# A change to a kernel

A Trainium2 kernel in Tile for eight cores. Each change is traced through the code before it is run; then its result is given, and at the end why.

## The inputs

From the reference program:

~~~python
kernel_name = 'mk_sandwich_d1_jaxref_r4_cc52a4'
_drawn_inputs = setup_float32
def setup_float32(seed: int=0):
    np.random.seed(seed)
    _w = jnp.asarray
    def _L0_attn_setup():
        import jax, jax.numpy as jnp
        import numpy as np
        import math
        D_MODEL = 256
        NUM_HEADS = 16
        key = jax.random.key(0)
        k1, k2, k3 = jax.random.split(key, 3)
        B, S = (2, 512)
        x = jax.random.normal(k1, (B, S, D_MODEL), dtype=jnp.float32)
        W_kqv = jax.random.normal(k2, (D_MODEL, 3 * D_MODEL), dtype=jnp.float32) * (1.0 / math.sqrt(D_MODEL))
        m = jax.random.normal(k3, (NUM_HEADS, 1, 1), dtype=jnp.float32)
        return {'x': x, 'W_kqv': W_kqv, 'm': m}
    _L0_attn_in = _L0_attn_setup()
    def _L0_ffn_setup():
        import jax, jax.numpy as jnp
        import numpy as np
        D_IN, D_HID = (256, 1024)
        def _ternary(key, shape):
            return jax.random.randint(key, shape, -1, 2).astype(jnp.float32)
        def _tlin(x, w, s):
            return jnp.einsum('bsi,oi->bso', x, w) * s
        key = jax.random.key(0)
        ks = jax.random.split(key, 12)
        inv = lambda fan: 1.0 / np.sqrt(fan).astype(np.float32)
        return {'x': jax.random.normal(ks[0], (4, 512, D_IN), dtype=jnp.float32), 'w1_w': _ternary(ks[1], (D_HID, D_IN)), 'w1_s': jax.random.uniform(ks[2], (D_HID,), dtype=jnp.float32) * inv(D_IN), 'w2_w': _ternary(ks[3], (D_HID, D_IN)), 'w2_s': jax.random.uniform(ks[4], (D_HID,), dtype=jnp.float32) * inv(D_IN), 'h1_w': _ternary(ks[5], (D_HID, D_HID)), 'h1_s': jax.random.uniform(ks[6], (D_HID,), dtype=jnp.float32) * inv(D_HID), 'h2_w': _ternary(ks[7], (D_HID, D_HID)), 'h2_s': jax.random.uniform(ks[8], (D_HID,), dtype=jnp.float32) * inv(D_HID), 'w3_w': _ternary(ks[9], (D_IN, D_HID)), 'w3_s': jax.random.uniform(ks[10], (D_IN,), dtype=jnp.float32) * inv(D_HID)}
    _L0_ffn_in = _L0_ffn_setup()
    _d = {'L0_attn_x': _L0_attn_in['x'], 'L0_attn_W_kqv': _L0_attn_in['W_kqv'], 'L0_attn_m': _L0_attn_in['m'], 'L0_ffn_w1_w': _L0_ffn_in['w1_w'], 'L0_ffn_w1_s': _L0_ffn_in['w1_s'], 'L0_ffn_w2_w': _L0_ffn_in['w2_w'], 'L0_ffn_w2_s': _L0_ffn_in['w2_s'], 'L0_ffn_h1_w': _L0_ffn_in['h1_w'], 'L0_ffn_h1_s': _L0_ffn_in['h1_s'], 'L0_ffn_h2_w': _L0_ffn_in['h2_w'], 'L0_ffn_h2_s': _L0_ffn_in['h2_s'], 'L0_ffn_w3_w': _L0_ffn_in['w3_w'], 'L0_ffn_w3_s': _L0_ffn_in['w3_s']}
    _x0 = _d['L0_attn_x']
    _d['L0_attn_x'] = jax.random.normal(jax.random.fold_in(jax.random.key(0), 1), (2, 2048, 256), dtype=_x0.dtype)
    del _x0
    return _d
def setup_float32(seed=0):
    import zlib
    import numpy as np
    out = dict(_drawn_inputs(seed))
    spreads = {}
    factors = {}
    for name, (base, spread) in spreads.items():
        noise = np.random.default_rng([zlib.crc32(name.encode()), seed]).standard_normal(out[name].shape)
        drawn = base * np.exp(spread * noise) if base else spread * noise
        out[name] = jnp.asarray(drawn.astype(out[name].dtype))
    for name, factor in factors.items():
        out[name] = (out[name] * factor).astype(out[name].dtype)
    return out
def setup_inputs():
    return {k: jnp.asarray(v).astype(jnp.bfloat16) for k, v in setup_float32(0).items()}
~~~

## The kernel

This version passes the check below.

~~~python
import contextlib
import numpy as np
import ml_dtypes
import concourse.bass as bass
from concourse import mybir
BF = mybir.dt.bfloat16
F32 = mybir.dt.float32
I32 = mybir.dt.int32
ALU = mybir.AluOpType
ACT = mybir.ActivationFunctionType
EPS = 1e-5
S = 2048
D = 256
H = 16
HID = 1024
NT = 4
def input_shard_spec():
    return {"L0_attn_x": ("core_a", None, None)}
def _tables():
    bf = ml_dtypes.bfloat16
    aug_k = np.zeros((128, 512), np.float32)
    n = np.arange(512)
    for a in range(4):
        aug_k[32 * a + 16] = n % 128
        aug_k[32 * a + 17] = n - n % 128
        aug_k[32 * a + 20] = 1.0
    aug_q = np.zeros((4, 128, 512), np.float32)
    strip = np.zeros((4, 128, 32), np.float32)
    for i in range(4):
        q = 4 * n + i
        for a in range(4):
            aug_q[i, 32 * a + 18] = q % 128
            aug_q[i, 32 * a + 19] = q - q % 128
        k_l = np.arange(128)[:, None]
        r = np.arange(32)[None, :]
        strip[i] = np.where(k_l <= 4 * r + i, 0.0, -1.0e30)
    sel = np.zeros((128, 3), np.float32)
    for a in range(4):
        sel[32 * a + 16 : 32 * a + 18, 0] = 1.0
        sel[32 * a + 18 : 32 * a + 20, 1] = 1.0
        sel[32 * a + 17, 2] = 1.0
    ident = np.eye(128, dtype=np.float32)
    return aug_k.astype(bf), aug_q.astype(bf), strip.astype(bf), sel, ident.astype(bf)
def kernel(tc, ins, outs):
    nc = tc.nc
    aug_k_np, aug_q_np, strip_np, sel_np, ident_np = _tables()
    aug_k_d = nc.inline_tensor(aug_k_np, name="aug_k_d")
    aug_q_d = nc.inline_tensor(aug_q_np, name="aug_q_d")
    strip_d = nc.inline_tensor(strip_np, name="strip_d")
    sel_d = nc.inline_tensor(sel_np, name="sel_d")
    ident_d = nc.inline_tensor(ident_np, name="ident_d")
    x = ins["L0_attn_x"]
    w_kqv = ins["L0_attn_W_kqv"]
    m_in = ins["L0_attn_m"]
    out = outs[0]
    groups = [list(range(8))]
    pid_a = nc.scalar.partition_id() % 4
    pid_p = nc.gpsimd.partition_id() % 4
    PE = mybir.EngineType.PE
    AC = mybir.EngineType.Activation
    with contextlib.ExitStack() as st:
        const = st.enter_context(tc.sbuf_pool(name="const", bufs=1))
        stat = st.enter_context(tc.sbuf_pool(name="stat", bufs=6))
        work = st.enter_context(tc.sbuf_pool(name="work", bufs=2))
        ppool = st.enter_context(tc.sbuf_pool(name="ppool", bufs=2))
        ps_s = st.enter_context(tc.psum_pool(name="ps_s", bufs=1))
        ps_o = st.enter_context(tc.psum_pool(name="ps_o", bufs=1))
        ps_m = st.enter_context(tc.psum_pool(name="ps_m", bufs=2))
        xk = [const.tile([128, 4, D], BF, name=f"xk{n}") for n in range(4)]
        xq = const.tile([128, NT, D], BF, name="xq")
        wsb = const.tile([128, 2, 3 * D], BF, name="wsb")
        ident = const.tile([128, 128], BF, name="ident")
        aug_k = const.tile([128, 512], BF, name="aug_k")
        aug_q = const.tile([128, 512], BF, name="aug_q")
        strip = const.tile([128, 32], BF, name="strip")
        sel = const.tile([128, 3], F32, name="sel")
        mt = const.tile([128, 4], BF, name="mt")
        def load_xk(n):
            nc.sync.dma_start(
                out=xk[n][:], in_=x[0, 512 * n : 512 * (n + 1), :].rearrange("(j p) d -> p j d", p=128)
            )
        load_xk(0)
        xq_src = x[0].rearrange("(t r i) d -> i r t d", t=NT, r=128, i=4)
        nc.scalar.dma_start(out=xq[:], in_=xq_src[bass.ds(pid_a, 1)].rearrange("o r t d -> (o r) t d"))
        nc.sync.dma_start(out=wsb[:], in_=w_kqv[:, :].rearrange("(c p) n -> p c n", p=128))
        nc.sync.dma_start(out=ident[:], in_=ident_d[:, :])
        nc.gpsimd.dma_start(out=sel[:], in_=sel_d[:, :])
        nc.vector.memset(mt[:], 0.0)
        m_v = m_in[:, :, :].rearrange("(g a) b c -> a (b c) g", a=4)
        for a in range(4):
            nc.gpsimd.dma_start(out=mt[32 * a + 16 : 32 * a + 20, :], in_=m_v[a].broadcast_to([4, 4]))
        nc.gpsimd.dma_start(out=aug_q[:], in_=aug_q_d[bass.ds(pid_p, 1)].rearrange("o p n -> (o p) n"))
        nc.gpsimd.dma_start(out=strip[:], in_=strip_d[bass.ds(pid_p, 1)].rearrange("o p n -> (o p) n"))
        nc.sync.dma_start(out=aug_k[:], in_=aug_k_d[:, :])
        load_xk(1)
        def load_t(name, rows, cols):
            w = ins[name]
            t_ = const.tile([128, cols // 128, rows], BF, name=name + "_T")
            nc.sync.dma_start_transpose(out=t_[:], in_=w[:, :])
            return t_
        def load_s(name, rows):
            sb = const.tile([128, rows], BF, name=name + "_b")
            nc.gpsimd.dma_start(out=sb[:], in_=ins[name][:].unsqueeze(0).broadcast_to([128, rows]))
            return sb
        h1t = load_t("L0_ffn_h1_w", HID, HID)
        load_xk(2)
        load_xk(3)
        w1t = load_t("L0_ffn_w1_w", HID, D)
        w2t = load_t("L0_ffn_w2_w", HID, D)
        h2t = load_t("L0_ffn_h2_w", HID, HID)
        w3t = load_t("L0_ffn_w3_w", D, HID)
        s_h1 = load_s("L0_ffn_h1_s", HID)
        s_w1 = load_s("L0_ffn_w1_s", HID)
        s_w2 = load_s("L0_ffn_w2_s", HID)
        s_h2 = load_s("L0_ffn_h2_s", HID)
        s_w3 = load_s("L0_ffn_w3_s", D)
        def fold_scale(eng, wt, sb, chunks):
            for c in range(chunks):
                eng.tensor_tensor(out=wt[:, c, :], in0=wt[:, c, :], in1=sb[:], op=ALU.mult)
        neg_half = const.tile([128, 4], F32, name="neg_half")
        nc.gpsimd.memset(neg_half[:], -0.5)
        kcol = const.tile([128, 4, 4], F32, name="kcol")
        qcol = const.tile([128, 4], F32, name="qcol")
        cneg = const.tile([128, 4], F32, name="cneg")
        wkp = const.tile([128, 2, H, 32], BF, name="wkp")
        wqp = const.tile([128, 2, H, 32], BF, name="wqp")
        va = const.tile([128, 16, H, 17], BF, name="va")
        nc.vector.memset(wkp[:], 0.0)
        nc.vector.memset(wqp[:], 0.0)
        nc.gpsimd.memset(va[:, :, :, 16:17], 1.0)
        pdiag = {}
        for n in (3, 2):
            for b in range(2):
                t_ = const.tile([128, n, 4, 128], BF, name=f"pdiag{n}_{b}")
                nc.gpsimd.memset(t_[:], 0.0)
                pdiag[n, b] = t_
        for c in range(2):
            nc.vector.tensor_copy(
                out=wkp[:, c, :, 0:16], in_=wsb[:, c, 0:256].rearrange("p (h e) -> p h e", e=16)
            )
            nc.vector.tensor_scalar(
                out=wqp[:, c, :, 0:16], in0=wsb[:, c, 256:512].rearrange("p (h e) -> p h e", e=16),
                scalar1=1.0 / 16.0, scalar2=None, op0=ALU.mult,
            )
        nc.vector.tensor_scalar(out=qcol[:], in0=mt[:], scalar1=sel[:, 0:1], scalar2=None, op0=ALU.mult)
        nc.vector.tensor_scalar(out=cneg[:], in0=mt[:], scalar1=0.0, scalar2=-1.0, op0=ALU.max, op1=ALU.mult)
        nc.vector.tensor_scalar(out=cneg[:], in0=cneg[:], scalar1=sel[:, 1:2], scalar2=None, op0=ALU.mult)
        for n in range(4):
            nc.vector.scalar_tensor_tensor(
                out=kcol[:, n, :], in0=sel[:, 2:3].broadcast_to([128, 4]), scalar=512.0 * n, in1=cneg[:],
                op0=ALU.mult, op1=ALU.add,
            )
        def rstd_of(mv, n):
            r = stat.tile([128, 4], F32, name="rstd")
            nc.vector.tensor_scalar(out=r[:, 0:n], in0=mv, scalar1=EPS, scalar2=None, op0=ALU.add)
            nc.gpsimd.tensor_tensor(out=r[:, 0:n], in0=r[:, 0:n], in1=neg_half[:, 0:n], op=ALU.pow)
            return r
        def normalize(src, name, eng):
            mv = stat.tile([128, 4, 2], F32, name="mv")
            for j in range(4):
                bs = stat.tile([128, 6], F32, name="bs")
                nc.vector.bn_stats(out=bs[:], in_=src[:, j, :])
                nc.vector.bn_aggr(out=mv[:, j, :], in_=bs[:])
            r = rstd_of(mv[:, :, 1], 4)
            xh = const.tile([128, 4, D], BF, name=name)
            for j in range(4):
                eng.tensor_scalar(
                    out=xh[:, j, :], in0=src[:, j, :], scalar1=mv[:, j, 0:1], scalar2=r[:, j : j + 1],
                    op0=ALU.subtract, op1=ALU.mult,
                )
            return xh
        def transposed(xh, name, copy):
            pst = ps_m.tile([128, 2, 512], BF, name="ps")
            for j in range(4):
                for c in range(2):
                    nc.tensor.transpose(
                        pst[:, c, 128 * j : 128 * (j + 1)], xh[:, j, 128 * c : 128 * (c + 1)], ident[:]
                    )
            xt = const.tile([128, 2, 512], BF, name=name)
            copy(out=xt[:], in_=pst[:])
            return xt
        ka, qa = {}, {}
        def project_strips(w, xt, g, out, col, aug):
            ps = ps_m.tile([128, 512], F32, name="ps")
            for c in range(2):
                nc.tensor.matmul(
                    ps[:], lhsT=w[:, c, 4 * g : 4 * g + 4, :], rhs=xt[:, c, :], start=(c == 0), stop=(c == 1)
                )
            nc.vector.scalar_tensor_tensor(
                out=out, in0=ps[:], scalar=col, in1=aug[:], op0=ALU.add, op1=ALU.add
            )
        def chunk_pieces(n, xh):
            hold = {}
            def tr():
                hold["xt"] = transposed(xh, f"xt{n}", nc.vector.tensor_copy)
                ka[n] = const.tile([128, 4, 512], BF, name=f"ka{n}")
            def k_piece(g):
                project_strips(wkp, hold["xt"], g, ka[n][:, g, :], kcol[:, n, g : g + 1], aug_k)
            def v_piece(jj):
                ps = ps_m.tile([128, 2, D], F32, name="ps")
                for u in range(2):
                    j = 2 * jj + u
                    for c in range(2):
                        nc.tensor.matmul(
                            ps[:, u, :], lhsT=hold["xt"][:, c, 128 * j : 128 * (j + 1)], rhs=wsb[:, c, 512:768],
                            start=(c == 0), stop=(c == 1),
                        )
                return lambda: nc.scalar.copy(
                    out=va[:, 4 * n + 2 * jj : 4 * n + 2 * jj + 2, :, 0:16],
                    in_=ps[:].rearrange("p u (h e) -> p u h e", e=16),
                )
            out = [(0.6, tr)]
            out += [(0.55, lambda g=g: k_piece(g)) for g in range(4)]
            out += [(0.55, lambda jj=jj: v_piece(jj)) for jj in range(2)]
            return out
        banks = []
        for t in range(NT):
            for s in range(t + 1):
                for h in range(H):
                    banks.append((t, s, h))
        units = []
        p_ = 0
        while p_ < len(banks):
            n = 3 if len(units) % 2 == 0 else 2
            units.append(banks[p_ : p_ + n])
            p_ += n
        NU = len(units)
        sps, pts, otile, attn = {}, {}, {}, {}
        def emit_qk(u):
            n = 3 if u % 2 == 0 else 2
            ps = ps_s.tile([128, n, 512], F32, name=f"s{n}")
            sps[u] = ps
            for kk in range(4):
                for b, (t, s, h) in enumerate(units[u]):
                    g, a = h // 4, h % 4
                    lo = 32 * kk if s == t else 0
                    nc.tensor.matmul(
                        ps[:, b, 128 * kk + lo : 128 * kk + 128],
                        lhsT=ka[s][32 * a : 32 * a + 21, g, 128 * kk : 128 * kk + 128],
                        rhs=qa[g][32 * a : 32 * a + 21, 128 * t + lo : 128 * t + 128],
                        start=True, stop=True,
                    )
        def strided(base, dims):
            return bass.AP(tensor=base.tensor, offset=base.offset, ap=[base.ap[0]] + dims)
        def emit_exp(u):
            n = 3 if u % 2 == 0 else 2
            ps = sps.pop(u)
            diag = [b for b, (t, s, h) in enumerate(units[u]) if s == t]
            full = [b for b, (t, s, h) in enumerate(units[u]) if s != t]
            src = {}
            if diag:
                d0, d1 = diag[0], diag[-1] + 1
                nd = d1 - d0
                base = ps[:, d0, 0:32]
                strips = strided(base, [[512, nd], [160, 4], [1, 32]])
                mk = strip[:].unsqueeze(1).unsqueeze(1).broadcast_to([128, nd, 4, 32])
                nc.vector.tensor_tensor(out=strips, in0=strips, in1=mk, op=ALU.add)
                pd = pdiag[n, (u // 2) % 2]
                for b in diag:
                    src[b] = pd
            if full:
                f0, f1 = full[0], full[-1] + 1
                pt = ppool.tile([128, n, 4, 128], BF, name=f"pt{n}")
                for b in full:
                    src[b] = pt
                nc.scalar.activation(
                    out=pt[:, f0:f1].rearrange("p a k q -> p a (k q)"), in_=ps[:, f0:f1, :], func=ACT.Exp
                )
            if diag:
                for kk in range(4):
                    lo = 32 * kk
                    nc.scalar.activation(
                        out=pd[:, d0:d1, kk, lo:128], in_=ps[:, d0:d1, 128 * kk + lo : 128 * kk + 128], func=ACT.Exp
                    )
            pts[u] = src
        def emit_pv(u):
            src = pts.pop(u)
            for b, (t, s, h) in enumerate(units[u]):
                first = s == 0 and h == 0
                if first:
                    otile[t] = ps_o.tile([128, H, 17], F32, name="o")
                for kk in range(4):
                    nc.tensor.matmul(
                        otile[t][:, h, :], lhsT=src[b][:, b, kk, :], rhs=va[:, 4 * s + kk, h, :],
                        start=(first and kk == 0), stop=(s == t and kk == 3), skip_group_check=True,
                    )
                if s == t and h == H - 1:
                    o = otile[t]
                    rec = stat.tile([128, H], F32, name="rec")
                    nc.vector.reciprocal(rec[:], o[:, :, 16])
                    at = const.tile([128, H, 16], F32, name=f"at{t}")
                    nc.vector.tensor_tensor(
                        out=at[:], in0=o[:, :, 0:16], in1=rec[:].unsqueeze(2).broadcast_to([128, H, 16]), op=ALU.mult
                    )
                    attn[t] = at
        def small_ln(src, dst, dt_):
            mv = stat.tile([128, 2], F32, name="mv1")
            bs = stat.tile([128, 6], F32, name="bs1")
            nc.vector.bn_stats(out=bs[:], in_=src)
            nc.vector.bn_aggr(out=mv[:], in_=bs[:])
            r = rstd_of(mv[:, 1:2], 1)
            y = work.tile([128, D], dt_, name=dst)
            nc.vector.tensor_scalar(
                out=y[:], in0=src, scalar1=mv[:, 0:1], scalar2=r[:, 0:1], op0=ALU.subtract, op1=ALU.mult
            )
            return y
        def ffn_pieces(t, cc, sem, mine, every):
            hold = {}
            def pre():
                atf = attn[t][:].rearrange("p h e -> p (h e)")
                lnx = small_ln(atf, "lnx", F32)
                x1 = work.tile([128, D], F32, name="x1")
                nc.vector.tensor_tensor(out=x1[:], in0=lnx[:], in1=xq[:, t, :], op=ALU.add)
                hold["x1"] = x1
                hold["xh"] = small_ln(x1[:], "xh1", BF)
            def tr():
                pst = ps_m.tile([128, 2, 128], BF, name="ps")
                for c in range(2):
                    nc.tensor.transpose(pst[:, c, :], hold["xh"][:, 128 * c : 128 * (c + 1)], ident[:])
                xt1 = work.tile([128, 2, 128], BF, name="xt1")
                nc.vector.tensor_copy(out=xt1[:], in_=pst[:])
                hold["xt"] = xt1
                hold["h0"] = work.tile([128, 8, 128], BF, name="h0")
            def l0_a(half):
                pa = ps_m.tile([128, 4, 128], F32, name="ps")
                hold["pa"] = pa
                for u in range(4):
                    mm = 4 * half + u
                    for c in range(2):
                        nc.tensor.matmul(
                            pa[:, u, :], lhsT=w1t[:, c, 128 * mm : 128 * (mm + 1)], rhs=hold["xt"][:, c, :],
                            start=(c == 0), stop=(c == 1),
                        )
            def l0_b(half):
                pa = hold["pa"]
                pb = ps_m.tile([128, 4, 128], F32, name="ps")
                for u in range(4):
                    mm = 4 * half + u
                    for c in range(2):
                        nc.tensor.matmul(
                            pb[:, u, :], lhsT=w2t[:, c, 128 * mm : 128 * (mm + 1)], rhs=hold["xt"][:, c, :],
                            start=(c == 0), stop=(c == 1),
                        )
                def act():
                    th = work.tile([128, 4, 128], F32, name="th")
                    nc.scalar.activation(out=th[:], in_=pa[:], func=ACT.Tanh, scale=0.5)
                    zz = work.tile([128, 4, 128], F32, name="zz")
                    nc.vector.scalar_tensor_tensor(
                        out=zz[:], in0=th[:], scalar=1.0, in1=pa[:], op0=ALU.add, op1=ALU.mult
                    )
                    nc.vector.scalar_tensor_tensor(
                        out=hold["h0"][:, 4 * half : 4 * half + 4, :], in0=zz[:], scalar=0.5, in1=pb[:],
                        op0=ALU.mult, op1=ALU.mult,
                    )
                return act
            def hidden(li, half, part):
                wt = (h1t, h2t)[li]
                src = hold[f"h{li}"]
                if part == 0:
                    hold["pp", half] = ps_m.tile([128, 4, 128], F32, name="ps")
                pp = hold["pp", half]
                for u in (2 * part, 2 * part + 1):
                    mm = 4 * half + u
                    for c in range(8):
                        nc.tensor.matmul(
                            pp[:, u, :], lhsT=wt[:, c, 128 * mm : 128 * (mm + 1)], rhs=src[:, c, :],
                            start=(c == 0), stop=(c == 7),
                        )
                if half == 1 and part == 1:
                    def act():
                        dst = work.tile([128, 8, 128], BF, name=f"h{li + 1}")
                        hold[f"h{li + 1}"] = dst
                        for hf in range(2):
                            nc.scalar.activation(
                                out=dst[:, 4 * hf : 4 * hf + 4, :], in_=hold["pp", hf][:], func=ACT.Gelu
                            )
                    return act
            def last():
                po = ps_m.tile([128, D], F32, name="ps")
                for c in range(8):
                    nc.tensor.matmul(
                        po[:], lhsT=hold["h2"][:, c, :], rhs=w3t[:, c, :], start=(c == 0), stop=(c == 7)
                    )
                l2 = small_ln(po[:], "l2", F32)
                nc.vector.tensor_tensor(out=mine[:], in0=l2[:], in1=hold["x1"][:], op=ALU.add)
                cc.remote_dma_broadcast_einops(every[:], mine[:], remote_sem=sem, repeat="R p f -> S p R f")
                cc.wait_inc(sem, 16, acquire=[every[:]])
                dst = out[:, :, :].rearrange("b (t r i) d -> t r b (i d)", t=NT, r=128, i=4)[t]
                nc.sync.dma_start(out=dst, in_=every[:].rearrange("r (b i) d -> r b (i d)", b=2))
            out_ = [(0.0, pre), (0.9, None), (0.15, tr), (0.4, None)]
            for half in range(2):
                out_ += [(0.55, lambda half=half: l0_a(half)), (0.55, lambda half=half: l0_b(half))]
            out_ += [(0.7, None)]
            for li in range(2):
                for half in range(2):
                    for part in range(2):
                        out_.append((1.05, lambda li=li, half=half, part=part: hidden(li, half, part)))
                out_ += [(0.7, None)]
            out_.append((1.05, last))
            return out_
        mines = [const.tile([128, D], BF, name=f"mine{t}") for t in range(NT)]
        everys = [const.tile([128, 8, D], BF, name=f"every{t}") for t in range(NT)]
        xhq = normalize(xq, "xhq", nc.vector)
        xh = {0: normalize(xk[0], "xh0", nc.vector)}
        filler = []
        pending = []
        def run_pending():
            while pending:
                pending.pop(0)()
        def fill(budget):
            while filler and budget > 0:
                cost, fn = filler.pop(0)
                budget -= cost
                if fn is not None:
                    later = fn()
                    if later is not None:
                        pending.append(later)
            return budget
        def unit_of(t):
            idx = max(i for i, b in enumerate(banks) if b[0] == t)
            return next(k for k, un in enumerate(units) if banks[idx] in un)
        with tc.manual_schedule(engines={PE, AC}):
            xqt = transposed(xhq, "xqt", nc.scalar.copy)
            for g in range(4):
                qa[g] = const.tile([128, 512], BF, name=f"qa{g}")
                project_strips(wqp, xqt, g, qa[g][:], qcol[:, g : g + 1], aug_q)
            for cost, fn in chunk_pieces(0, xh[0]):
                later = fn()
                if later is not None:
                    later()
            xh[1] = normalize(xk[1], "xh1k", nc.gpsimd)
            xh[2] = normalize(xk[2], "xh2k", nc.gpsimd)
            xh[3] = normalize(xk[3], "xh3k", nc.gpsimd)
            fold_scale(nc.vector, w1t, s_w1, 2)
            fold_scale(nc.vector, w2t, s_w2, 2)
            fold_scale(nc.gpsimd, h1t, s_h1, 8)
            fold_scale(nc.gpsimd, h2t, s_h2, 8)
            fold_scale(nc.vector, w3t, s_w3, 8)
            filler += chunk_pieces(1, xh[1])
            filler += chunk_pieces(2, xh[2])
            filler += chunk_pieces(3, xh[3])
            coll = None
            emit_qk(0)
            emit_qk(1)
            emit_exp(0)
            bal = 0.0
            for u in range(1, NU + 1):
                if u < NU:
                    emit_exp(u)
                run_pending()
                if u + 1 < NU:
                    emit_qk(u + 1)
                emit_pv(u - 1)
                for t in range(NT - 1):
                    if u - 1 == unit_of(t):
                        if coll is None and t == 0:
                            pass
                        if t >= 0:
                            if coll is None:
                                coll = tc.collective(
                                    replica_groups=groups, shared_outs=[e[:] for e in everys], sems=NT
                                )
                                cc = st.enter_context(coll)
                            filler += ffn_pieces(t, cc, cc.sems[t], mines[t], everys[t])
                bal = min(fill(bal + 0.73), 0.73)
            run_pending()
            fill(1e9) if False else None
            while filler or pending:
                fill(0.01)
                run_pending()
            filler += ffn_pieces(NT - 1, cc, cc.sems[NT - 1], mines[NT - 1], everys[NT - 1])
            while filler or pending:
                fill(0.01)
                run_pending()
~~~

## The check

Each version is built for the chip and then run in the instruction-level simulator with its race detector on. The run must end, and the outputs must be finite and agree with the reference within bounds. A version can fail by a data race, a semaphore race, a deadlock, NaN or inf, wrong values, a read of memory that it has not written, or a refusal by the build. The simulator fills memory that was never written with NaN and refuses most reads of bytes that still belong to an earlier tile. Tile gives a tile its slot at its first write; tiles of one tag take their slots in the order in which the code first writes them, while other ready work may be reordered; a deadlock over slots is found when the kernel is built. The race detector takes semaphore waits and drains, with what follows from them, as order. Queue order serves between TensorE's matmuls and transposes, except in the row-tile case below; on another engine it does not order a compute instruction's write after an earlier compute instruction's read, whatever the distance. It also counts as data races, when nothing orders them, two engines on one PSUM bank and 32-partition quadrant, reads included; two matmuls from different row tiles of one tiling mode into one bank and quadrant; and two Pool instructions in which different Q7 cores both read or both write the same 16 partitions, the cores being counted from each operand's start partition. A wait on an engine's compute instruction covers its earlier compute instructions. Most reads of SBUF or PSUM bytes last written under another tensor's name are refused, padding included.

## Change 1, to the kernel above

~~~diff
--- before.py
+++ after.py
@@ -54,8 +54,8 @@
     m_in = ins["L0_attn_m"]
     out = outs[0]
     groups = [list(range(8))]
-    pid_a = nc.scalar.partition_id() % 4
     pid_p = nc.gpsimd.partition_id() % 4
+    pid_t = nc.tensor.partition_id() % 4
     PE = mybir.EngineType.PE
     AC = mybir.EngineType.Activation
     with contextlib.ExitStack() as st:
@@ -75,24 +75,28 @@
         strip = const.tile([128, 32], BF, name="strip")
         sel = const.tile([128, 3], F32, name="sel")
         mt = const.tile([128, 4], BF, name="mt")
-        def load_xk(n):
-            nc.sync.dma_start(
+        neg_half = const.tile([128, 4], F32, name="neg_half")
+        nc.gpsimd.memset(neg_half[:], -0.5)
+        nc.vector.memset(mt[:], 0.0)
+        def load_xk(n, eng):
+            eng.dma_start(
                 out=xk[n][:], in_=x[0, 512 * n : 512 * (n + 1), :].rearrange("(j p) d -> p j d", p=128)
             )
-        load_xk(0)
-        xq_src = x[0].rearrange("(t r i) d -> i r t d", t=NT, r=128, i=4)
-        nc.scalar.dma_start(out=xq[:], in_=xq_src[bass.ds(pid_a, 1)].rearrange("o r t d -> (o r) t d"))
-        nc.sync.dma_start(out=wsb[:], in_=w_kqv[:, :].rearrange("(c p) n -> p c n", p=128))
+        load_xk(0, nc.sync)
+        nc.scalar.dma_start(out=wsb[:], in_=w_kqv[:, :].rearrange("(c p) n -> p c n", p=128))
         nc.sync.dma_start(out=ident[:], in_=ident_d[:, :])
-        nc.gpsimd.dma_start(out=sel[:], in_=sel_d[:, :])
-        nc.vector.memset(mt[:], 0.0)
+        nc.scalar.dma_start(out=sel[:], in_=sel_d[:, :])
         m_v = m_in[:, :, :].rearrange("(g a) b c -> a (b c) g", a=4)
         for a in range(4):
-            nc.gpsimd.dma_start(out=mt[32 * a + 16 : 32 * a + 20, :], in_=m_v[a].broadcast_to([4, 4]))
+            (nc.gpsimd, nc.sync)[a % 2].dma_start(
+                out=mt[32 * a + 16 : 32 * a + 20, :], in_=m_v[a].broadcast_to([4, 4])
+            )
         nc.gpsimd.dma_start(out=aug_q[:], in_=aug_q_d[bass.ds(pid_p, 1)].rearrange("o p n -> (o p) n"))
+        nc.sync.dma_start(out=aug_k[:], in_=aug_k_d[:, :])
         nc.gpsimd.dma_start(out=strip[:], in_=strip_d[bass.ds(pid_p, 1)].rearrange("o p n -> (o p) n"))
-        nc.sync.dma_start(out=aug_k[:], in_=aug_k_d[:, :])
-        load_xk(1)
+        load_xk(1, nc.sync)
+        load_xk(2, nc.sync)
+        load_xk(3, nc.sync)
         def load_t(name, rows, cols):
             w = ins[name]
             t_ = const.tile([128, cols // 128, rows], BF, name=name + "_T")
@@ -100,62 +104,45 @@
             return t_
         def load_s(name, rows):
             sb = const.tile([128, rows], BF, name=name + "_b")
-            nc.gpsimd.dma_start(out=sb[:], in_=ins[name][:].unsqueeze(0).broadcast_to([128, rows]))
+            nc.sync.dma_start(out=sb[:], in_=ins[name][:].unsqueeze(0).broadcast_to([128, rows]))
             return sb
-        h1t = load_t("L0_ffn_h1_w", HID, HID)
-        load_xk(2)
-        load_xk(3)
+        s_h1 = load_s("L0_ffn_h1_s", HID)
+        s_h2 = load_s("L0_ffn_h2_s", HID)
         w1t = load_t("L0_ffn_w1_w", HID, D)
         w2t = load_t("L0_ffn_w2_w", HID, D)
+        h1t = load_t("L0_ffn_h1_w", HID, HID)
         h2t = load_t("L0_ffn_h2_w", HID, HID)
         w3t = load_t("L0_ffn_w3_w", D, HID)
-        s_h1 = load_s("L0_ffn_h1_s", HID)
         s_w1 = load_s("L0_ffn_w1_s", HID)
         s_w2 = load_s("L0_ffn_w2_s", HID)
-        s_h2 = load_s("L0_ffn_h2_s", HID)
         s_w3 = load_s("L0_ffn_w3_s", D)
-        def fold_scale(eng, wt, sb, chunks):
-            for c in range(chunks):
-                eng.tensor_tensor(out=wt[:, c, :], in0=wt[:, c, :], in1=sb[:], op=ALU.mult)
-        neg_half = const.tile([128, 4], F32, name="neg_half")
-        nc.gpsimd.memset(neg_half[:], -0.5)
+        def fold_scale(eng, wt, sb, lo, hi):
+            eng.tensor_tensor(
+                out=wt[:, lo:hi, :], in0=wt[:, lo:hi, :],
+                in1=sb[:].unsqueeze(1).broadcast_to([128, hi - lo, sb.shape[1]]), op=ALU.mult,
+            )
         kcol = const.tile([128, 4, 4], F32, name="kcol")
         qcol = const.tile([128, 4], F32, name="qcol")
         cneg = const.tile([128, 4], F32, name="cneg")
+        qaug = const.tile([128, 4, 512], BF, name="qaug")
         wkp = const.tile([128, 2, H, 32], BF, name="wkp")
         wqp = const.tile([128, 2, H, 32], BF, name="wqp")
         va = const.tile([128, 16, H, 17], BF, name="va")
         nc.vector.memset(wkp[:], 0.0)
         nc.vector.memset(wqp[:], 0.0)
-        nc.gpsimd.memset(va[:, :, :, 16:17], 1.0)
+        nc.vector.memset(va[:, :, :, 16:17], 1.0)
         pdiag = {}
         for n in (3, 2):
             for b in range(2):
                 t_ = const.tile([128, n, 4, 128], BF, name=f"pdiag{n}_{b}")
-                nc.gpsimd.memset(t_[:], 0.0)
+                nc.vector.memset(t_[:], 0.0)
                 pdiag[n, b] = t_
-        for c in range(2):
-            nc.vector.tensor_copy(
-                out=wkp[:, c, :, 0:16], in_=wsb[:, c, 0:256].rearrange("p (h e) -> p h e", e=16)
-            )
-            nc.vector.tensor_scalar(
-                out=wqp[:, c, :, 0:16], in0=wsb[:, c, 256:512].rearrange("p (h e) -> p h e", e=16),
-                scalar1=1.0 / 16.0, scalar2=None, op0=ALU.mult,
-            )
-        nc.vector.tensor_scalar(out=qcol[:], in0=mt[:], scalar1=sel[:, 0:1], scalar2=None, op0=ALU.mult)
-        nc.vector.tensor_scalar(out=cneg[:], in0=mt[:], scalar1=0.0, scalar2=-1.0, op0=ALU.max, op1=ALU.mult)
-        nc.vector.tensor_scalar(out=cneg[:], in0=cneg[:], scalar1=sel[:, 1:2], scalar2=None, op0=ALU.mult)
-        for n in range(4):
-            nc.vector.scalar_tensor_tensor(
-                out=kcol[:, n, :], in0=sel[:, 2:3].broadcast_to([128, 4]), scalar=512.0 * n, in1=cneg[:],
-                op0=ALU.mult, op1=ALU.add,
-            )
         def rstd_of(mv, n):
             r = stat.tile([128, 4], F32, name="rstd")
             nc.vector.tensor_scalar(out=r[:, 0:n], in0=mv, scalar1=EPS, scalar2=None, op0=ALU.add)
             nc.gpsimd.tensor_tensor(out=r[:, 0:n], in0=r[:, 0:n], in1=neg_half[:, 0:n], op=ALU.pow)
             return r
-        def normalize(src, name, eng):
+        def normalize(src, name, engs):
             mv = stat.tile([128, 4, 2], F32, name="mv")
             for j in range(4):
                 bs = stat.tile([128, 6], F32, name="bs")
@@ -164,52 +151,64 @@
             r = rstd_of(mv[:, :, 1], 4)
             xh = const.tile([128, 4, D], BF, name=name)
             for j in range(4):
-                eng.tensor_scalar(
+                engs[j].tensor_scalar(
                     out=xh[:, j, :], in0=src[:, j, :], scalar1=mv[:, j, 0:1], scalar2=r[:, j : j + 1],
                     op0=ALU.subtract, op1=ALU.mult,
                 )
             return xh
-        def transposed(xh, name, copy):
-            pst = ps_m.tile([128, 2, 512], BF, name="ps")
-            for j in range(4):
-                for c in range(2):
-                    nc.tensor.transpose(
-                        pst[:, c, 128 * j : 128 * (j + 1)], xh[:, j, 128 * c : 128 * (c + 1)], ident[:]
-                    )
-            xt = const.tile([128, 2, 512], BF, name=name)
-            copy(out=xt[:], in_=pst[:])
-            return xt
-        ka, qa = {}, {}
-        def project_strips(w, xt, g, out, col, aug):
-            ps = ps_m.tile([128, 512], F32, name="ps")
-            for c in range(2):
-                nc.tensor.matmul(
-                    ps[:], lhsT=w[:, c, 4 * g : 4 * g + 4, :], rhs=xt[:, c, :], start=(c == 0), stop=(c == 1)
-                )
-            nc.vector.scalar_tensor_tensor(
-                out=out, in0=ps[:], scalar=col, in1=aug[:], op0=ALU.add, op1=ALU.add
-            )
+        ka, qa, xt = {}, {}, {}
         def chunk_pieces(n, xh):
             hold = {}
             def tr():
-                hold["xt"] = transposed(xh, f"xt{n}", nc.vector.tensor_copy)
+                pst = ps_m.tile([128, 2, 512], BF, name="ps")
+                xt[n] = const.tile([128, 2, 512], BF, name=f"xt{n}")
                 ka[n] = const.tile([128, 4, 512], BF, name=f"ka{n}")
+                for c in range(2):
+                    for j in range(4):
+                        nc.tensor.transpose(
+                            pst[:, c, 128 * j : 128 * (j + 1)], xh[:, j, 128 * c : 128 * (c + 1)], ident[:]
+                        )
+                nc.vector.tensor_copy(out=xt[n][:, 0, :], in_=pst[:, 0, :])
+                nc.scalar.copy(out=xt[n][:, 1, :], in_=pst[:, 1, :])
+            def q_piece():
+                ps = ps_m.tile([128, 4, 128], F32, name="ps")
+                qa[n] = const.tile([128, 4, 128], BF, name=f"qa{n}")
+                xv = xt[n][:].rearrange("p c (r i) -> p c r i", i=4)
+                for g in range(4):
+                    for c in range(2):
+                        nc.tensor.matmul(
+                            ps[:, g, :], lhsT=wqp[:, c, 4 * g : 4 * g + 4, :],
+                            rhs=xv[:, c, :, bass.ds(pid_t, 1)].rearrange("p r o -> p (r o)"),
+                            start=(c == 0), stop=(c == 1),
+                        )
+                nc.vector.tensor_tensor(
+                    out=qa[n][:], in0=ps[:], in1=qaug[:, :, 128 * n : 128 * (n + 1)], op=ALU.add
+                )
             def k_piece(g):
-                project_strips(wkp, hold["xt"], g, ka[n][:, g, :], kcol[:, n, g : g + 1], aug_k)
+                ps = ps_m.tile([128, 512], F32, name="ps")
+                for c in range(2):
+                    nc.tensor.matmul(
+                        ps[:], lhsT=wkp[:, c, 4 * g : 4 * g + 4, :], rhs=xt[n][:, c, :],
+                        start=(c == 0), stop=(c == 1),
+                    )
+                nc.vector.scalar_tensor_tensor(
+                    out=ka[n][:, g, :], in0=ps[:], scalar=kcol[:, n, g : g + 1], in1=aug_k[:],
+                    op0=ALU.add, op1=ALU.add,
+                )
             def v_piece(jj):
                 ps = ps_m.tile([128, 2, D], F32, name="ps")
                 for u in range(2):
                     j = 2 * jj + u
                     for c in range(2):
                         nc.tensor.matmul(
-                            ps[:, u, :], lhsT=hold["xt"][:, c, 128 * j : 128 * (j + 1)], rhs=wsb[:, c, 512:768],
+                            ps[:, u, :], lhsT=xt[n][:, c, 128 * j : 128 * (j + 1)], rhs=wsb[:, c, 512:768],
                             start=(c == 0), stop=(c == 1),
                         )
                 return lambda: nc.scalar.copy(
                     out=va[:, 4 * n + 2 * jj : 4 * n + 2 * jj + 2, :, 0:16],
                     in_=ps[:].rearrange("p u (h e) -> p u h e", e=16),
                 )
-            out = [(0.6, tr)]
+            out = [(0.6, tr), (0.55, q_piece)]
             out += [(0.55, lambda g=g: k_piece(g)) for g in range(4)]
             out += [(0.55, lambda jj=jj: v_piece(jj)) for jj in range(2)]
             return out
@@ -237,7 +236,7 @@
                     nc.tensor.matmul(
                         ps[:, b, 128 * kk + lo : 128 * kk + 128],
                         lhsT=ka[s][32 * a : 32 * a + 21, g, 128 * kk : 128 * kk + 128],
-                        rhs=qa[g][32 * a : 32 * a + 21, 128 * t + lo : 128 * t + 128],
+                        rhs=qa[t][32 * a : 32 * a + 21, g, lo:128],
                         start=True, stop=True,
                     )
         def strided(base, dims):
@@ -400,8 +399,25 @@
             return out_
         mines = [const.tile([128, D], BF, name=f"mine{t}") for t in range(NT)]
         everys = [const.tile([128, 8, D], BF, name=f"every{t}") for t in range(NT)]
-        xhq = normalize(xq, "xhq", nc.vector)
-        xh = {0: normalize(xk[0], "xh0", nc.vector)}
+        xh = {0: normalize(xk[0], "xh0", [nc.vector] * 4)}
+        for c in range(2):
+            nc.scalar.activation(
+                out=wqp[:, c, :, 0:16], in_=wsb[:, c, 256:512].rearrange("p (h e) -> p h e", e=16),
+                func=ACT.Copy, scale=1.0 / 16.0,
+            )
+            nc.scalar.copy(out=wkp[:, c, :, 0:16], in_=wsb[:, c, 0:256].rearrange("p (h e) -> p h e", e=16))
+        nc.vector.tensor_scalar(out=qcol[:], in0=mt[:], scalar1=sel[:, 0:1], scalar2=None, op0=ALU.mult)
+        nc.vector.tensor_scalar(out=cneg[:], in0=mt[:], scalar1=0.0, scalar2=-1.0, op0=ALU.max, op1=ALU.mult)
+        nc.vector.tensor_scalar(out=cneg[:], in0=cneg[:], scalar1=sel[:, 1:2], scalar2=None, op0=ALU.mult)
+        for n in range(4):
+            nc.vector.scalar_tensor_tensor(
+                out=kcol[:, n, :], in0=sel[:, 2:3].broadcast_to([128, 4]), scalar=512.0 * n, in1=cneg[:],
+                op0=ALU.mult, op1=ALU.add,
+            )
+        for g in range(4):
+            nc.vector.tensor_scalar(
+                out=qaug[:, g, :], in0=aug_q[:], scalar1=qcol[:, g : g + 1], scalar2=None, op0=ALU.add
+            )
         filler = []
         pending = []
         def run_pending():
@@ -419,56 +435,76 @@
         def unit_of(t):
             idx = max(i for i, b in enumerate(banks) if b[0] == t)
             return next(k for k, un in enumerate(units) if banks[idx] in un)
+        def now(piece):
+            later = piece[1]()
+            if later is not None:
+                later()
+        ccs = []
+        done_proj = [0]
+        def counted(pieces):
+            def wrap(fn):
+                def run():
+                    done_proj[0] += 1
+                    return fn()
+                return run
+            return [(c, wrap(fn)) for c, fn in pieces]
+        def proj_left():
+            return 24 - done_proj[0]
+        def start_ffn(t):
+            if not ccs:
+                coll = tc.collective(replica_groups=groups, shared_outs=[e[:] for e in everys], sems=NT)
+                ccs.append(st.enter_context(coll))
+            cc = ccs[0]
+            return ffn_pieces(t, cc, cc.sems[t], mines[t], everys[t])
         with tc.manual_schedule(engines={PE, AC}):
-            xqt = transposed(xhq, "xqt", nc.scalar.copy)
-            for g in range(4):
-                qa[g] = const.tile([128, 512], BF, name=f"qa{g}")
-                project_strips(wqp, xqt, g, qa[g][:], qcol[:, g : g + 1], aug_q)
-            for cost, fn in chunk_pieces(0, xh[0]):
-                later = fn()
-                if later is not None:
-                    later()
-            xh[1] = normalize(xk[1], "xh1k", nc.gpsimd)
-            xh[2] = normalize(xk[2], "xh2k", nc.gpsimd)
-            xh[3] = normalize(xk[3], "xh3k", nc.gpsimd)
-            fold_scale(nc.vector, w1t, s_w1, 2)
-            fold_scale(nc.vector, w2t, s_w2, 2)
-            fold_scale(nc.gpsimd, h1t, s_h1, 8)
-            fold_scale(nc.gpsimd, h2t, s_h2, 8)
-            fold_scale(nc.vector, w3t, s_w3, 8)
-            filler += chunk_pieces(1, xh[1])
-            filler += chunk_pieces(2, xh[2])
-            filler += chunk_pieces(3, xh[3])
-            coll = None
+            c0 = chunk_pieces(0, xh[0])
+            now(c0[0])
+            now(c0[1])
+            now(c0[2])
+            now(c0[3])
             emit_qk(0)
+            now(c0[4])
+            now(c0[5])
             emit_qk(1)
+            now(c0[6])
+            now(c0[7])
+            xq_src = x[0].rearrange("(t r i) d -> i r t d", t=NT, r=128, i=4)
+            for n in range(1, 4):
+                xh[n] = normalize(xk[n], f"xh{n}", [nc.gpsimd] * 4)
+            nc.gpsimd.dma_start(out=xq[:], in_=xq_src[bass.ds(pid_p, 1)].rearrange("o r t d -> (o r) t d"))
+            fold_scale(nc.vector, w1t, s_w1, 0, 2)
+            fold_scale(nc.vector, w2t, s_w2, 0, 2)
+            for c in range(4):
+                fold_scale(nc.vector, h1t, s_h1, c, c + 1)
+            for c in range(4, 8):
+                fold_scale(nc.gpsimd, h1t, s_h1, c, c + 1)
+            for c in range(8):
+                fold_scale(nc.gpsimd, h2t, s_h2, c, c + 1)
+            fold_scale(nc.vector, w3t, s_w3, 0, 8)
+            for n in range(1, 4):
+                filler += counted(chunk_pieces(n, xh[n]))
             emit_exp(0)
             bal = 0.0
             for u in range(1, NU + 1):
                 if u < NU:
                     emit_exp(u)
                 run_pending()
+                need = units[u + 1][-1][0] if u + 1 < NU else 0
+                while need not in ka or proj_left() > 8 * (3 - need):
+                    fill(0.01)
+                    run_pending()
                 if u + 1 < NU:
                     emit_qk(u + 1)
                 emit_pv(u - 1)
                 for t in range(NT - 1):
                     if u - 1 == unit_of(t):
-                        if coll is None and t == 0:
-                            pass
-                        if t >= 0:
-                            if coll is None:
-                                coll = tc.collective(
-                                    replica_groups=groups, shared_outs=[e[:] for e in everys], sems=NT
-                                )
-                                cc = st.enter_context(coll)
-                            filler += ffn_pieces(t, cc, cc.sems[t], mines[t], everys[t])
-                bal = min(fill(bal + 0.73), 0.73)
+                        filler += start_ffn(t)
+                bal = min(fill(bal + 0.8), 0.8)
             run_pending()
-            fill(1e9) if False else None
             while filler or pending:
                 fill(0.01)
                 run_pending()
-            filler += ffn_pieces(NT - 1, cc, cc.sems[NT - 1], mines[NT - 1], everys[NT - 1])
+            filler += start_ffn(NT - 1)
             while filler or pending:
                 fill(0.01)
                 run_pending()
~~~

### Trace

**Step 1. Hunks in order.**
- `pid_a` goes and `pid_t = nc.tensor.partition_id() % 4` arrives.
- `neg_half` and `mt` memsets move up. `wsb` and `sel` load from ACT, `mt` from Pool and SP, and `xk` 1 to 3 earlier.
- FFN scales load from SP, and `fold_scale` becomes a 3-D op over a range of chunks.
- New `qaug` [128,4,512]. The `va` and `pdiag` memsets move to VectorE.
- `normalize` takes a list of engines. `xhq`, `xqt` and `transposed` go. `tr` splits its evacuation between VectorE and ACT.
- `q_piece` builds `qa[n]` [128,4,128] from `xt[n]` with a register offset. `emit_qk` reads `qa[t][..., g, lo:128]`.
- `wqp` and `wkp` are written by ACT; `qcol`, `cneg`, `kcol` and `qaug` come after `xh0`.
- The main part interleaves chunk 0 with `emit_qk`, adds a `while need not in ka ...` loop, raises the budget to 0.8 and loads `xq` late from Pool.

**Step 2. Does `q_piece` select the right tokens?** `xk` uses `(j p)`, so column 128j+p of `xt[n]` is token 512n+128j+p. `xv` splits columns as 4r+i, and `bass.ds(pid_t, 1)` picks i. Column r is therefore token 512n+4r+i. `xq_src` with `(t r i)` gives the same token for t=n. In `aug_q`, index 128n+r carries q=4(128n+r)+i, and the slice `128 * n : 128 * (n + 1)` matches. For n=3, r=127 both give 2044+i.

**Step 3. Does rounding `qaug` to bf16 lose anything?** Rows 32a+16 and 17 hold bf16 m over zeros of `aug_q`. Rows 18 and 19 hold q%128 and a multiple of 128 up to 1920, where `sel[:,0]` is zero. Every value is exact in bf16. The projection is zero on columns 16 to 31 of each strip because `wqp` was cleared there. No extra rounding reaches the position terms.

**Step 4. Operand rules of `q_piece`.** `rhs` has 128 partitions and a step of 4 bf16 elements, and a register offset of 0 to 3 elements stays 2-byte aligned. The four groups take 128 fp32 columns each, 2 KiB in all. Each group stops before the next starts, so clearing the bank's bits loses no open sum. The add has one PSUM input, `ps`, and one SBUF input, `qaug`. Singleton `o` in "p r o -> p (r o)" has a counterpart in the passing `(o r)`, whose strides also do not merge except through the size-1 dimension.

**Step 5. Do VectorE and ACT collide on `pst`?** [128,2,512] bf16 is 2 KiB, one bank. `nc.vector.tensor_copy(... pst[:, 0, :])` and `nc.scalar.copy(... pst[:, 1, :])` read the same bank in every quadrant, and the Trainium skill's PSUM page counts two readers on different engines as a collision. Tile's bank-overlap tracking serializes any same-bank pair of two engines within a tensor, reads included, so a semaphore stands between these copies. All eight transposes precede both.

**Step 6. Can the new ACT copy in `tr` deadlock?** PE and ACT keep code order, and tag `ps` has two slots. If one `fill` ran v0, v1 and `tr`, the transposes would need v0's slot. That slot is released by a deferred ACT copy which would sit behind `tr`'s own ACT copy: a cycle. The budgets must be run.
- u=1: 0.8, tr1 and q1, left -0.35.
- u=2: 0.45, k0, -0.10.
- u=3: 0.70, k1 and k2, -0.40.
- u=4: 0.40, k3, -0.15.
- u=5: unit 6 is banks 15 to 17, so `need` is 1. `proj_left()` is 18 > 16, so v0 and v1 each run with `run_pending()` after them. Then 0.65: tr2 and q2, -0.50.
- u=6: 0.30, k0, -0.25. u=7: 0.55, k1, about 0. Rounding decides whether k2 joins; both branches reach -0.30 with k3 done after u=8.
- u=9: 0.50, v0, -0.05.
- u=10: `run_pending()` emits v0's copy; then 0.75: v1 and tr3, -0.40.

The last trip puts v1 before tr3, but tr3's slot is v0's, whose ACT copy was already emitted. `tr` never follows both undrained v pieces.
- u=11: 0.40, q3. u=12: k0 and k1. u=13: k2. u=14: k3 and v0. u=15: v1, with 24 done.

No chunk is left for `need` 2, first met at u=18.

**Step 7. Deferred acts in the FFN.** `fill` returns a positive balance only when `filler` is empty. While work remains, a fill starts with at most 0.8, so `hidden` at 1.05 ends it. `hold["h1"]` is then set by `run_pending` before `hidden(1, ...)`. `l0_b(1)` followed by the 0.7 pause also ends a fill, so `h0` is complete in code before `hidden(0, ...)`. When `l0_b(0)` and `l0_a(1)` share a fill, the act closure keeps its own `pa`. PE waits for ACT, which first needs exp(u+1), whose `emit_qk(u + 1)` is earlier on PE. No cycle.

**Step 8. Chunk 0 order.** Before `emit_qk(0)` (heads 0 to 2, g=0) tr, q, k0 and k1 exist. Unit 1 has heads 3 and 4, so g=0 and 1. K groups 2 and 3 come before unit 2 is emitted. Both v copies are emitted at once by `now`, before `emit_pv(0)`. Slots of q and k pieces are freed by VectorE, whose inputs `qaug` and `kcol` are written earlier.

**Step 9. Moved reads and writes.** `wkp` and `wqp` are cleared by VectorE, then ACT fills 0:16; scale 1/16 is exact, as before. `va` column 16 is still set to 1. `xq` is written before `pre` reads it. `mt` is cleared, then four partitions per a arrive; all are plain copies without casts, legal on SP. `h1t` chunks 0–3 are scaled by VectorE and 4–7 by Pool, each once. `w3t` has its 8 chunks scaled in one op. All `sb` inputs start at partition 0. Tile tracks each.

**Step 10. Space and names.** `qaug` adds 4 KiB; `xhq` and `xqt` free 2 KiB each; `qa` stays at 4 KiB. PSUM is 3+2+1+2 = 8 banks as before. Is the new const name `xh1` a clash with work's `xh1`? The passing code already has `xt1` in both const and work, so equal names in two pools build.

**Step 11. Weighing.** No certain fault was found. The riskiest new access is the pair of reads of `pst`, closed by same-bank serialization, together with the ACT copy in `tr`, closed by the drain at u=10. What remains uncertain is whether the builder takes a PE register offset in a moving operand, which no printed line refuses. The forecast is that the version passes.

Verdict before the run: it passes the check (chance of passing: 83 in 100).

### Result

The version passed the check.

## Why change 1 passed

A near version read memory that it had not written, or went out of bounds:

~~~text
concourse.bass_interp.WorkerFailure: Worker process crashed during simulation: 1 (exit code 1), 2 (exit code 1), 3 (exit code 1), 4 (exit code 1), 5 (exit code 1), 6 (exit code 1), 7 (exit code 1), 8 (exit code 1)
Worker 1 raised RuntimeError: Attempt to read data for sbuf tensor xt1_426 (id: 79) accessed memory that's uninitialized
(The other workers' errors are in this exception's `raised`, and on stderr.)
~~~

From that version to this one:

~~~diff
--- before.py
+++ after.py
@@ -170,5 +170,5 @@
                         )
                 nc.vector.tensor_copy(out=xt[n][:, 0, :], in_=pst[:, 0, :])
-                return lambda: nc.scalar.copy(out=xt[n][:, 1, :], in_=pst[:, 1, :])
+                nc.scalar.copy(out=xt[n][:, 1, :], in_=pst[:, 1, :])
             def q_piece():
                 ps = ps_m.tile([128, 4, 128], F32, name="ps")
~~~

The place most likely to break is the order of emission around `xt[n]`. `q_piece` reads both halves of it, and the fillers can run it right after `tr`. The order follows from the code: `fill` puts any returned closure into `pending`, and only `run_pending()` emits it. At u=1 the budget is 0.8; `tr` costs 0.6 and leaves 0.2, so `q_piece` runs in the same `fill` before any `run_pending()`.

In the near version `tr` returned `lambda: nc.scalar.copy(out=xt[n][:, 1, :], ...)`. The matmuls of `q_piece` with c=1 were thus traced before the half they read had any writer, so Tile had no earlier write to make them wait for. The message says this of `xt1_426`, "uninitialized". That is the chunk tile: the one line that differs writes only chunk tiles, and the FFN's `xt1` is written whole by `nc.vector.tensor_copy(out=xt1[:], in_=pst[:])` inside its own `tr`. Chunk 0 was safe even there, because `now` calls the closure at once.

Here `nc.scalar.copy(out=xt[n][:, 1, :], in_=pst[:, 1, :])` is emitted inside `tr`, ahead of every reader. The copy then holds its place on ACT. The two evacuations read one PSUM bank from two engines, which Tile's same-bank tracking serializes.

The trace in hindsight. Step 6 comes nearest to the fault: its count, "tr1 and q1" in the fill at u=1, is the pairing that broke the near version, but the step used it only for slots. Step 5 named the bank conflict on `pst`, and no step asked whether both halves of `xt[n]` are emitted before `q_piece` reads them. The reasons given for the pass hold, though the trace left this main risk unexamined. The result settles for the build and the simulator the doubt of step 11 about "a PE register offset in a moving operand"; a run on a chip is not run.

To carry over. Where a piece may return a closure that a queue emits later, check whether the next piece can run before that closure and read what it writes, with the budgets counted trip by trip.
